# A change to a kernel

A Trainium2 kernel in raw Bass. Each change is traced through the code before it is run; then its result is given, and at the end why.

## The inputs

The reference program's inputs, by name, type and shape:

~~~text
x: float32 [3125, 64]
src: int32 [100000]
dst: int32 [100000]
edge_weight: float32 [100000]
L1_gnn_W_self: float32 [64, 64]
L1_gnn_b_self: float32 [64]
L1_gnn_W_neigh: float32 [64, 64]
L1_gnn_b_neigh: float32 [64]
L2_gnn_Wxz: float32 [3, 64, 64]
L2_gnn_bxz: float32 [64]
L2_gnn_Whz: float32 [3, 64, 64]
L2_gnn_bhz: float32 [64]
L2_gnn_Wxr: float32 [3, 64, 64]
L2_gnn_bxr: float32 [64]
L2_gnn_Whr: float32 [3, 64, 64]
L2_gnn_bhr: float32 [64]
L2_gnn_Wxh: float32 [3, 64, 64]
L2_gnn_bxh: float32 [64]
L2_gnn_Whh: float32 [3, 64, 64]
L2_gnn_bhh: float32 [64]
L3_gnn_qTrans: float32 [64, 64]
L3_gnn_kTrans: float32 [64, 64]
L3_gnn_vTrans: float32 [64, 64]
~~~

## The kernel

This version passes the check below. Parts that the changes do not touch are left out, as marked.

~~~python
from contextlib import ExitStack
import concourse.bass as bass
from concourse import mybir
P = 128
N = 3125
D = 64
E = 100000
HEADS = 4
HD = D // HEADS
T = -(-N // P)
NR = T * P
LAST = N - (T - 1) * P
G = 10
GE = G * P
NG = -(-E // GE)
ECP = NG * G
FULL = E // GE
REST = (E - FULL * GE) // G
CELLS = NR * NR
TILE_CELLS = NR * P
LANDED = 16 * G
ZEROED_AHEAD = 4
LOAD_EVERY = 2
LOADS_FROM = T - ZEROED_AHEAD
assert NG % 2 and LOADS_FROM + LOAD_EVERY * (T - 1) <= NG
PAD = NR - 1
BANK = 512
CHUNKS = [(c, min(BANK, NR - c)) for c in range(0, NR, BANK)]
PAIRS = T // 2
NPROP = 6
KEPT = 5
STREAMED = T - KEPT
# ... lines 33 to 35 left out
RING = 5
VW = 32
# ... lines 38 to 47 left out
def gnn_layers(nc, x, src, dst, edge_weight, W_self, b_self, W_neigh, b_neigh,
               Wxz, bxz, bhz, Wxh, bxh, bhh, qTrans, kTrans, vTrans, out):
    with ExitStack() as ctx:
        def sb(name, shape, dt, c=ctx):
            return c.enter_context(nc.sbuf_tensor(name, shape, dt))
        table = nc.dram_tensor("table", [CELLS + GE, 2], F32, kind="Internal").ap()
        keys_dram = nc.dram_tensor("keys_dram", [NG, P * G], F32, kind="Internal").ap()
        weights_dram = nc.dram_tensor("weights_dram", [NR, NR], F32, kind="Internal").ap()
# ... lines 56 to 61 stand in the diff
            "deg_out": sb("deg_out", [P, T], F32),
            "w_self": sb("w_self", [D + 1, D], F32),
# ... lines 64 to 70 left out
        with ExitStack() as c:
            build_matrices(nc, c, k, sb, table, keys_dram, weights_dram, counts_dram, x, src, dst, edge_weight,
                           W_self, b_self, W_neigh, b_neigh, Wxz, bxz, bhz, Wxh, bxh, bhh, qTrans, kTrans, vTrans)
        with ExitStack() as c:
            propagating_layers(nc, c, k, sb, weights_dram, counts_dram)
        with ExitStack() as c:
            attention_layer(nc, c, k, sb, counts_dram, out)
def build_matrices(nc, c, k, sb, table, keys_dram, weights_dram, counts_dram, x, src, dst, edge_weight,
                   W_self, b_self, W_neigh, b_neigh, Wxz, bxz, bhz, Wxh, bxh, bhh, qTrans, kTrans, vTrans):
    def sem(name):
        return c.enter_context(nc.semaphore(name))
    ZEROS = 2 * NR // 4
    src_i, dst_i = sb("src_i", [P, ECP], I32, c), sb("dst_i", [P, ECP], I32, c)
    w_e = sb("w_e", [P, ECP], F32, c)
    partition = sb("partition", [P, G], F32, c)
    keys = sb("keys", [P, ECP], F32, c)
# ... lines 87 to 93 stand in the diff
    zero_bf = sb("zero_bf", [1, P], BF16, c)
    ones_f = sb("ones_f", [P, P], F32, c)
# ... lines 96 to 102 left out
    schedule = sb("schedule", [1, 2, T], F32, c)
    load_at = sb("load_at", [1, T + 1], F32, c)
# ... lines 105 to 111 stand in the diff
    is_row, is_tile = sb("is_row", [P, 2, G, P], BF16, c), sb("is_tile", [P, 2, G, T], BF16, c)
    first_rel = sb("first_rel", [P, 2, G], F32, c)
    cell = sb("cell", [P, 2, G], U32, c)
    amount = sb("amount", [P, 2, G, 2], F32, c)
    cells = sb("cells", [P, T, P, 2], F32, c)
    w_tile, c_tile = sb("w_tile", [P, 2, T, P], F32, c), sb("c_tile", [P, 2, T, P], F32, c)
    deg_parts = sb("deg_parts", [P, T, T], F32, c)
    neigh_in = sb("neigh_in", [D, 2, D], F32, c)
    self_in = sb("self_in", [D, D], F32, c)
    bias_in = sb("bias_in", [D + 1, 3 * D], F32, c)
# ... lines 122 to 129 stand in the diff
    dve_step, pool_step, turned_copied = sem("dve_step"), sem("pool_step"), sem("turned_copied")
    keys_ready, keys_stored = sem("keys_ready"), sem("keys_stored")
    extremes_ready, extremes_turned = sem("extremes_ready"), sem("extremes_turned")
    needs_ready, group_started = sem("needs_ready"), sem("group_started")
    row_landed = [sem(f"row_landed{b}") for b in range(2)]
    compared, equal_ready = sem("compared"), sem("equal_ready")
    totals_ready, cells_ready = sem("totals_ready"), sem("cells_ready")
    scattered, group_taken = sem("scattered"), sem("group_taken")
# ... lines 138 to 156 stand in the diff
                     (self_in[:], W_self), (neigh_in[:, 0], W_neigh), (neigh_in[:, 1], W_neigh),
                     (k["qk"][:, 0:D], qTrans), (k["qk"][:, D:2 * D], kTrans), (k["v"][:], vTrans)]
            for g, w in enumerate((Wxz, Wxh)):
                cols = slice(g * D, (g + 1) * D)
                small += [(k["cheb0"][0:D, cols], w[0]), (cheb2_in[:, cols], w[2])]
                for half in range(2):
                    rows = slice(half * D, (half + 1) * D)
                    small += [(k["cheb1"][rows, cols], w[1]), (k["cheb2"][rows, cols], w[2])]
            for to, frm in small:
                sp.dma_start(to, frm).then_inc(small_landed, 16)
            row = slice(D, D + 1)
            for to, frm in ((k["w_self"][row, :], b_self), (bias_in[row, 0:D], b_neigh),
                            (k["cheb0"][row, 0:D], bxz), (bias_in[row, D:2 * D], bhz),
                            (k["cheb0"][row, D:2 * D], bxh), (bias_in[row, 2 * D:3 * D], bhh)):
                sp.dma_start(to, frm.rearrange("(a f) -> a f", a=1)).then_inc(small_landed, 16)
            sp.wait_ge(keys_ready, 1)
            sp.dma_start(keys_dram.rearrange("g (p j) -> p g j", j=G),
                         keys[:].rearrange("p (g j) -> p g j", j=G)).then_inc(keys_stored, 16)
            sp.wait_ge(keys_stored, 16)
            def load_row(g, b):
                sp.dma_start(key_row[:, b, :], keys_dram[bass.ds(g, 1), :].to_broadcast([P, GE])
                             ).then_inc(row_landed[b], 16)
            for b in range(2):
                load_row(b, b)
            with sp.Fori(1, NG // 2) as i:
                for b in range(2):
                    sp.wait_ge(compared, 2 * i - 1 + b)
                    load_row(2 * i + b, b)
            sp.wait_ge(compared, NG - 2)
            load_row(NG - 1, 0)
# ... lines 187 to 192 stand in the diff
            def zero_tile(t):
                for quarter in range(4):
                    cols = slice(quarter * ZEROS, (quarter + 1) * ZEROS)
                    act.dma_start(blocks[bass.ds(t, 1), :, cols].rearrange("a p c -> (a p) c"), zeros[:]
                                  ).then_inc(quarter_zeroed, 16)
                act.wait_ge(quarter_zeroed, 64 * t + 64)
                act.sem_inc(tiles_zeroed, 1)
            for t in range(2):
                zero_tile(t)
            act.wait_ge(turned_ready, 1)
            nc.scalar.copy(k["w_neigh"][:], turned[:, 0, 0:D]).then_inc(turned_copied, 1)
            nc.scalar.copy(k["w_self"][0:D, :], turned[0:D, 0, D:2 * D]).then_inc(turned_copied, 1)
            act.wait_ge(needs_ready, 4)
            for t in range(2, ZEROED_AHEAD):
                zero_tile(t)
            with act.Fori(ZEROED_AHEAD, T) as t:
                start = act.value_load(zero_need[0:1, bass.ds(t, 1)], min_val=1, max_val=T)
                act.wait_ge(group_started, start)
                zero_tile(t)
            whole = table[0:CELLS].rearrange("(d s p c) two -> d p s (c two)", d=T, p=P, c=P)
            for b in range(2):
                act.sem_inc(stored[b], 32)
            def load(t):
                need = act.value_load(load_need[0:1, bass.ds(t, 1)], min_val=LANDED, max_val=LANDED * NG)
                act.wait_ge(scattered, need)
                act.dma_start(cells[:].rearrange("p s c two -> p s (c two)"),
                              whole[bass.ds(t, 1)].rearrange("a p s c -> (a p) s c")).then_inc(cells_landed, 16)
            def split(t, b, n):
                act.wait_ge(cells_landed, 16 * t + 16)
                act.wait_ge(stored[b], 32 * n + 32)
                for s in range(T):
                    ins = nc.scalar.activation(w_tile[:, b, s], cells[:, s, :, 0], ACT.Copy,
                                               accum_out=deg_parts[:, s, bass.ds(t, 1)])
                ins.then_inc(w_split, 1)
                nc.scalar.copy(c_tile[:, b], cells[:, :, :, 1]).then_inc(c_split, 1)
            def store(t, b):
                start = act.value_load(store_need[0:1, bass.ds(t, 1)], min_val=LANDED, max_val=LANDED * NG)
                act.wait_ge(scattered, start)
# ... lines 231 to 250 stand in the diff
            steps = [0]
            def link(ins):
                steps[0] += 1
                ins.then_inc(dve_step, 1)
                dve.wait_ge(dve_step, steps[0])
            nc.vector.memset(src_i[:], PAD).then_inc(edges_cleared, 1)
            nc.vector.memset(dst_i[:], PAD).then_inc(edges_cleared, 1)
            nc.vector.memset(w_e[:], 0.0).then_inc(edges_cleared, 1)
            nc.vector.memset(zeros[:], 0.0).then_inc(zeros_ready, 1)
            nc.vector.memset(k["x"][:, T - 1, :], 0.0).then_inc(small_cleared, 1)
            nc.vector.memset(ones_bf[:], 1.0).then_inc(small_cleared, 1)
# ... lines 262 to 269 stand in the diff
                                           ).then_inc(keys_ready, 1)
            dve.wait_ge(keys_ready, 1)
            link(nc.vector.tensor_scalar(dst_i[:], dst_i[:], P - 1, None, ALU.bitwise_and))
# ... lines 273 to 278 stand in the diff
            link(nc.vector.tensor_tensor(w_e[:], w_e[:], parts[:, :, 1], ALU.subtract))
            link(nc.vector.tensor_copy(parts[:, :, 2], w_e[:]))
# ... lines 281 to 287 stand in the diff
            dve.wait_ge(pool_step, 8)
            nc.vector.tensor_scalar(uses[:, 1], tiles_iota[0:NG, :], group_extremes[:, 0:1], group_less[0:NG, :],
# ... lines 290 to 293 left out
            nc.vector.tensor_scalar(zeroed_need[:], turned[0:1, 1, 0:NG], 1.0, None, ALU.add).then_inc(needs_ready, 1)
# ... lines 295 to 297 left out
            link(nc.vector.tensor_scalar(schedule[:, 0], tiles_iota[0:1, :], float(LOAD_EVERY * LANDED),
                                         float(LOADS_FROM * LANDED), ALU.mult, ALU.add))
            link(nc.vector.tensor_scalar(schedule[:, 1], tiles_iota[0:1, :], float(1 - ZEROED_AHEAD), None, ALU.add))
            link(nc.vector.memset(load_at[:, T:T + 1], float(NG * LANDED)))
# ... lines 302 to 307 stand in the diff
                                           ALU.add, ALU.min).then_inc(needs_ready, 1)
            def compare(g, b, landed):
                dve.wait_ge(row_landed[b], landed)
                for j in range(G):
                    ins = nc.vector.tensor_scalar(equal[b][:, j * GE:(j + 1) * GE], key_row[:, b, :],
                                                  keys[:, bass.ds(g * G + j, 1)], None, ALU.is_equal)
                ins.then_inc(compared, 1)
                edges = bass.ds(g * G, G)
                nc.vector.tensor_copy(parts_g[:, b], parts[:, edges, :])
                nc.vector.tensor_tensor(keys_rel[:, b], keys[:, edges], dummy[:], ALU.subtract)
                nc.vector.tensor_tensor(is_row[:, b], rows_iota[:].unsqueeze(1).to_broadcast([P, G, P]),
                                        dst_i[:, edges].unsqueeze(2).to_broadcast([P, G, P]), ALU.is_equal)
# ... lines 320 to 322 left out
                diagonal = equal[b][:].rearrange("p (j r) -> p j r", j=G)[:, :, 0:GE:G]
# ... lines 324 to 326 left out
            def choose_cells(g, b):
                dve.wait_ge(totals_ready, g + 1)
                sums = totals[:, b, 0:8 * G].rearrange("p (j c) -> p j c", c=8)
                nc.vector.scalar_tensor_tensor(first_rel[:, b], sums[:, :, 4], 0.0, keys_rel[:, b],
                                               ALU.is_equal, ALU.mult).then_inc(firsts_ready, 1)
                dve.wait_ge(firsts_ready, g + 1)
                nc.vector.tensor_reduce(amount[:, b, :, 0], sums[:, :, 0:3], AX.X, ALU.add)
                nc.vector.tensor_copy(amount[:, b, :, 1], sums[:, :, 3]).then_inc(totals_free, 1)
                nc.vector.tensor_tensor(cell[:, b], first_rel[:, b], dummy[:], ALU.add).then_inc(cells_ready, 1)
# ... lines 336 to 339 left out
            with dve.Fori(1, NG // 2) as i:
# ... lines 341 to 350 left out
            row = slice(D, D + 1)
            link(nc.vector.tensor_tensor(k["cheb0"][0:D, :], k["cheb0"][0:D, :], cheb2_in[:], ALU.subtract))
            link(nc.vector.tensor_scalar(k["cheb2"][:], k["cheb2"][:], 2.0, None, ALU.mult))
# ... lines 354 to 360 stand in the diff
            pe.wait_ge(small_landed, 16 * SMALL)
# ... lines 362 to 369 left out
            for n in range(2):
                ins = nc.tensor.transpose(turned[0:T, 1, (n + 1) * P:(n + 1) * P + NG], uses[:, n],
                                          k["ident"][0:NG, 0:NG])
            ins.then_inc(extremes_turned, 1)
            pe.wait_ge(extremes_ready, 3)
            pe.wait_ge(needs_ready, 1)
            for n in range(2):
                ins = nc.tensor.matmul(turned[0:1, 1, n * P:n * P + T], tile_uses[:, n:n + 1], k["ident"][0:T, 0:T],
                                       start=True, stop=True, skip_group_check=True)
            ins.then_inc(extremes_turned, 1)
            nc.tensor.matmul(degrees[:, 0:T], zero_bf[:], zero_bf[:, 0:T], start=True, stop=False, skip_group_check=True)
            def add_up(g, b):
                pe.wait_ge(totals_free, g + 1)
                pe.wait_ge(equal_ready, g + 1)
                by_column = equal[b][:, 0:G * GE].rearrange("p (j q m) -> p j m q", j=G, m=G)
# ... lines 385 to 395 stand in the diff
                ins.then_inc(totals_ready, 1)
            with pe.Fori(0, NG // 2) as i:
# ... lines 398 to 401 left out
        def _(pool):
# ... lines 403 to 416 left out
            nc.gpsimd.iota(landed_count[:], pattern=[[1, 1]], base=LANDED, channel_multiplier=LANDED,
# ... lines 418 to 426 left out
            pool.wait_ge(needs_ready, 4)
            pool.wait_ge(dummies_zeroed, 16)
            def scatter(g, b):
# ... lines 430 to 433 left out
                for j in range(G):
                    nc.gpsimd.indirect_dma_start(
                        out=table, out_offset=bass.IndirectOffsetOnAxis(ap=cell[:, b, j:j + 1], axis=0),
                        in_=amount[:, b, j, :], in_offset=None, compute_op=ALU.add).then_inc(scattered, 16)
# ... lines 438 to 440 left out
            pool.wait_ge(scattered, LANDED)
            scatter(1, 1)
            with pool.Fori(1, NG // 2) as i:
                for b in range(2):
                    pool.wait_ge(cells_ready, 2 * i + b + 1)
                    pool.wait_ge(scattered, (2 * i + b) * LANDED)
                    scatter(2 * i + b, b)
            pool.wait_ge(cells_ready, NG)
            pool.wait_ge(scattered, (NG - 1) * LANDED)
            scatter(NG - 1, 0)
            pool.wait_ge(scattered, LANDED * NG)
def layer_norm(nc, dve, link, x, h, centred, stat, var_ready, std_ready, layer):
    whole = [P, T, D]
    link(nc.vector.tensor_reduce(stat[:, 0], x[:], AX.X, ALU.add))
    link(nc.vector.tensor_scalar(stat[:, 0], stat[:, 0], 1.0 / D, None, ALU.mult))
    link(nc.vector.tensor_tensor(centred[:], x[:], stat[:, 0].unsqueeze(2).to_broadcast(whole), ALU.subtract))
    link(nc.vector.tensor_tensor(h[:], centred[:], centred[:], ALU.mult))
    link(nc.vector.tensor_reduce(stat[:, 1], h[:], AX.X, ALU.add))
    nc.vector.tensor_scalar(stat[:, 1], stat[:, 1], 1.0 / D, EPS, ALU.mult, ALU.add).then_inc(var_ready, 1)
    dve.wait_ge(std_ready, layer + 1)
    link(nc.vector.reciprocal(stat[:, 0], stat[:, 2]))
    link(nc.vector.tensor_tensor(centred[:], centred[:], stat[:, 0].unsqueeze(2).to_broadcast(whole), ALU.mult))
    link(nc.vector.tensor_scalar(h[:], centred[:], 0.0, None, ALU.max))
def propagating_layers(nc, c, k, sb, weights_dram, counts_dram):
# ... lines 465 to 472 stand in the diff
    y_t = sb("y_t", [P, 2, NR], F32, c)
    tiles = sb("tiles", [P, 2, 2, NR], F32, c)
    resident = sb("resident", [P, KEPT, NR], F32, c)
# ... lines 476 to 479 left out
    banks = c.enter_context(nc.psum_tensor("banks", [P, 8, BANK], F32))
# ... lines 481 to 483 left out
    order = {name: n for n, name in enumerate(stages)}
    banks_filled, banks_read = sem("banks_filled"), sem("banks_read")
    consts_set, dve_step = sem("consts_set"), sem("dve_step_c")
    var_ready, std_ready = sem("var_ready"), sem("std_ready")
# ... lines 488 to 494 left out
    resident_landed, resident_used = sem("resident_landed"), sem("resident_used")
    USES = STREAMED // 4
    with nc.Block() as block:
        @block.sync
# ... lines 499 to 515 stand in the diff
                act.wait_ge(var_ready, layer + 1)
                nc.scalar.activation(stat[:, 2], stat[:, 1], ACT.Sqrt).then_inc(std_ready, 1)
            def copy_banks(stage, to, rows):
                act.wait_ge(banks_filled, order[stage] + 1)
                for n, (c0, w) in enumerate(CHUNKS):
                    ins = nc.scalar.copy(to[rows, c0:c0 + w], banks[rows, n, 0:w])
                ins.then_inc(banks_read, 1)
            def feed(prop):
                act.wait_ge(xs_ready, prop + 1)
                with act.Fori(0, USES) as i:
                    for b in range(2):
                        act.wait_ge(slot_free[b][1], USES * prop + i + 1)
                        nc.scalar.copy(xs_pair[:, b], xs[:, bass.ds(4 * i + 2 * b, 2), :]).then_inc(pair_ready[b], 1)
# ... lines 529 to 541 stand in the diff
            act.wait_ge(gate_ready, 1)
            nc.scalar.activation(tmp[:], gate[:, :, 0:D], ACT.Sigmoid, scale=-1.0).then_inc(gate_done, 1)
            nc.scalar.activation(h[:], gate[:, :, D:2 * D], ACT.Tanh).then_inc(gate_done, 1)
        @block.vector
        def _(dve):
            steps = [0]
            def link(ins):
                steps[0] += 1
                ins.then_inc(dve_step, 1)
                dve.wait_ge(dve_step, steps[0])
            def nodes_of(stage, width=D, bank=0):
                dve.wait_ge(banks_filled, order[stage] + 1)
                return flat[:, bank * BANK:bank * BANK + T * width].rearrange("p (t f) -> p t f", f=width)
# ... lines 555 to 561 stand in the diff
            link(nc.vector.tensor_tensor(clipped[:, 1], clipped[:, 1], scale[:, INV], ALU.max))
            nc.vector.tensor_scalar(clipped[:, 0], k["deg_in"][:], 1.0, None, ALU.max).then_inc(deg_ready, 1)
# ... lines 564 to 567 left out
            link(nc.vector.tensor_tensor(scale[:, DIS], scale[:, DIS], scale[:, ROOT], ALU.mult))
            link(nc.vector.tensor_scalar(scale[:, NDIS], scale[:, DIS], -1.0, None, ALU.mult))
# ... lines 570 to 577 stand in the diff
                    nc.vector.tensor_tensor(xs[:], y, per_node(TWICE), ALU.mult).then_inc(xs_ready, 1)
                nc.vector.tensor_tensor(tmp[:], y, per_node(DINV), ALU.mult).then_inc(banks_read, 1)
# ... lines 580 to 586 stand in the diff
            link(nc.vector.tensor_tensor(x[:], own, x[:], ALU.add))
# ... lines 588 to 594 stand in the diff
            nc.vector.tensor_tensor(xs[:], y, per_node(TWICE), ALU.mult).then_inc(banks_read, 1)
            dve.wait_ge(banks_read, order["nodes4"] + 1)
# ... lines 597 to 601 left out
            nc.vector.tensor_tensor(gate[:], gate[:], own, ALU.add).then_inc(gate_ready, 1)
            dve.wait_ge(gate_done, 2)
            link(nc.vector.tensor_tensor(acc[:], tmp[:], h[:], ALU.mult))
            link(nc.vector.tensor_tensor(x[:], x[:], acc[:], ALU.add))
        @block.tensor
        def _(pe):
# ... lines 608 to 610 left out
            def product(prop, turn=None):
                begin(f"sums{prop}")
                for n, (c0, w) in enumerate(CHUNKS):
                    nc.tensor.matmul(banks[:, n, 0:w], zero_row[:, 0:P], zero_row[:, 0:w], start=True, stop=False,
                                     skip_group_check=True)
                def add(half, n, c0, w, features, tile):
                    return nc.tensor.matmul(banks[half * D:half * D + D, n, 0:w], features, tile[:, c0:c0 + w],
                                            start=False, stop=True, skip_group_check=True)
                def streamed(i):
                    for b in range(2):
                        pe.wait_ge(pair_ready[b], USES * prop + i + 1)
                        for f in range(2):
                            pe.wait_ge(tiles_landed[b][f], 16 * USES * prop + 16 * i + 16)
                            for n in range(ENDS[f], ENDS[f + 1]):
                                for half in range(2):
                                    ins = add(half, n, *CHUNKS[n], xs_pair[:, b, half], tiles[:, b, half])
                            ins.then_inc(slot_free[b][f], 1)
                for t in range(0, KEPT, 2):
                    streamed(t // 2)
                    if t == 0:
                        pe.wait_ge(resident_landed, 16 * (prop // 3 + 1))
                    for n, (c0, w) in enumerate(CHUNKS):
                        for half in range(min(2, KEPT - t)):
                            ins = add(half, n, c0, w, xs[:, STREAMED + t + half], resident[:, t + half])
                ins.then_inc(resident_used, 1)
                with pe.Fori(-(-KEPT // 2), USES) as i:
                    streamed(i)
                pe.wait_ge(slot_free[1][1], USES * prop + USES + 1)
                nc.tensor.matmul(banks[0:1, 7, 0:1], zero_row[:, 0:1], zero_row[:, 0:1], start=True, stop=True,
                                 skip_group_check=True).then_inc(banks_filled, 1)
            def by_nodes(stage, terms, width, bank=0, last=True):
                for t in range(T):
                    to = flat[:, bank * BANK + t * width:bank * BANK + (t + 1) * width]
                    for n, (lhs, rhs) in enumerate(terms):
                        ins = nc.tensor.matmul(to, lhs[:, t * P:(t + 1) * P], rhs, start=(n == 0),
                                               stop=(n == len(terms) - 1), skip_group_check=True)
                if last:
                    ins.then_inc(banks_filled, 1)
            def turn(layer, ready):
                begin(f"turn{layer}")
                pe.wait_ge(xs_ready, ready)
                for t in range(T):
                    ins = nc.tensor.transpose(flat[0:D, t * P:(t + 1) * P], h[:, t, :], k["ident"][:])
                ins.then_inc(banks_filled, 1)
# ... lines 655 to 661 stand in the diff
                by_nodes(f"nodes{prop}", [(y_t[:, 0], k["fold"][:])], D)
            turn(1, 4)
            product(3)
            begin("linear3")
            by_nodes("linear3", [(h_t, k["w_self"][:])], D, last=False)
# ... lines 667 to 675 left out
            by_nodes("gate_self", [(h_t, k["cheb0"][:])], 2 * D)
def attention_layer(nc, c, k, sb, counts_dram, out):
    def sem(name):
# ... lines 679 to 686 stand in the diff
    q6, k6 = sb("q6", [NPART * HD, HEADS, NR], BF16, c), sb("k6", [NPART * HD, HEADS, NR], BF16, c)
    v_all = sb("v_all", [P, T, HEADS, VW], F32, c)
# ... lines 689 to 695 left out
    banks = c.enter_context(nc.psum_tensor("banks_d", [P, 8, BANK], F32))
# ... lines 697 to 699 left out
    dve_step, consts_set = sem("dve_step_d"), sem("consts_set_d")
    var_ready, std_ready = sem("var_ready_d"), sem("std_ready_d")
# ... lines 702 to 713 left out
    USES = T // RING
    def over_tiles(eng, c_reg, body):
        with eng.Fori(0, T // RING) as i:
            for j in range(RING):
                body(RING * i + j, j, c_reg * USES + i, c_reg * T + RING * i + j)
    def over_chunks(eng, chunk):
        with eng.Fori(0, SC) as ci:
            chunk(ci, 4)
        chunk(SC, T - 4 * SC)
    low, high = slice(0, 2), slice(2, 4)
    LOOPED = (T - 2) // RING * RING
    with nc.Block() as block:
        @block.sync
        def _(sp):
            for n in range(3):
                sp.wait_ge(parts_ready, n + 1)
                sp.dma_start(parts_dram[n].rearrange("w h d n -> (w h d) n"), part[:, n]).then_inc(parts_stored, 16)
            sp.wait_ge(parts_stored, 48)
            for n in range(NPART):
                rows = slice(n * HD, (n + 1) * HD)
                sp.dma_start(q6[rows], parts_dram[QPART[n], 0].rearrange("h d n -> d h n")).then_inc(rows_placed, 16)
                sp.dma_start(k6[rows], parts_dram[KPART[n], 1].rearrange("h d n -> d h n")).then_inc(rows_placed, 16)
            blocks = counts_dram.rearrange("(s p) d -> p s d", p=P)
            def chunk(ci, width):
                def load(t, j, n, u):
                    sp.wait_ge(counts_turned, u + 1)
                    sp.dma_start(count[:, j, 0:width], blocks[:, bass.ds(4 * ci, width), bass.ds(t * P, P)]
                                 ).then_inc(count_landed[j], 16)
                over_tiles(sp, ci, load)
            over_chunks(sp, chunk)
            sp.wait_ge(out_ready, 1)
            sp.dma_start(out[0:(T - 1) * P].rearrange("(t p) f -> p t f", p=P), tmp[:, 0:T - 1]).then_inc(out_stored, 16)
            sp.dma_start(out[(T - 1) * P:N], tmp[0:LAST, T - 1]).then_inc(out_stored, 16)
            sp.wait_ge(out_stored, 32)
        @block.scalar
        def _(act):
            act.wait_ge(var_ready, 1)
            nc.scalar.activation(stat[:, 2], stat[:, 1], ACT.Sqrt).then_inc(std_ready, 1)
            act.wait_ge(turned, 1)
            for n, (c0, w) in enumerate(CHUNKS):
                nc.scalar.copy(h_t[:, c0:c0 + w], banks[0:D, n, 0:w]).then_inc(h_t_ready, 1)
            for n, (c0, w) in enumerate(CHUNKS):
                act.wait_ge(qk_ready, n + 1)
                ins = nc.scalar.copy(qk_t[:, c0:c0 + w], banks[:, n, 0:w])
            ins.then_inc(qk_copied, 1)
            act.wait_ge(consts_set, 2)
            nc.scalar.activation(stat[:, 0, 0:1], shift[:, 1:2], ACT.Exp)
            for f in range(2):
                act.sem_inc(scores_read[f], 1)
            def chunk(ci, width):
                W = width * P
# ... lines 765 to 777 left out
        def _(dve):
            steps = [0]
            def link(ins):
                steps[0] += 1
                ins.then_inc(dve_step, 1)
                dve.wait_ge(dve_step, steps[0])
            layer_norm(nc, dve, link, x, h, tmp, stat, var_ready, std_ready, 0)
            dve.sem_inc(h_ready, 1)
            nc.vector.memset(zero_row[:], 0.0).then_inc(consts_set, 1)
            nc.vector.memset(shift[:, 0:1], CLIP)
            nc.vector.memset(shift[:, 1:2], -CLIP).then_inc(consts_set, 1)
# ... lines 789 to 801 left out
            def weigher(ci, width):
                W = width * P
# ... lines 804 to 815 left out
                def turn(i, first):
                    for j in range(first, RING):
                        weigh(RING * i + j, j, ci * USES + i, ci * T + RING * i + j)
# ... lines 819 to 821 left out
                def first():
                    weigh(0, 0, ci * USES, ci * T)
                def others():
                    turn(0, 1)
                    with dve.Fori(1, USES) as i:
# ... lines 827 to 835 left out
            with dve.Fori(0, SC - 1) as ci:
# ... lines 837 to 841 left out
            link(nc.vector.tensor_scalar(den[:], o[:, :, :, HD], 1e-8, None, ALU.add))
            link(nc.vector.reciprocal(den[:], den[:]))
            link(nc.vector.tensor_tensor(tmp[:].rearrange("p t (h f) -> p (t h) f", h=HEADS),
# ... lines 845 to 847 left out
            nc.vector.tensor_tensor(tmp[:], tmp[:], x[:], ALU.add).then_inc(out_ready, 1)
        @block.tensor
        def _(pe):
            pe.wait_ge(h_ready, 1)
            for t in range(T):
                ins = nc.tensor.transpose(flat[0:D, t * P:(t + 1) * P], h[:, t, :], k["ident"][:])
            ins.then_inc(turned, 1)
            for n, (c0, w) in enumerate(CHUNKS):
                pe.wait_ge(h_t_ready, n + 1)
                nc.tensor.matmul(banks[:, n, 0:w], k["qk"][:], h_t[:, c0:c0 + w], start=True, stop=True
                                 ).then_inc(qk_ready, 1)
            pe.wait_ge(qk_copied, 1)
            for t in range(T):
                ins = nc.tensor.matmul(flat[:, t * D:(t + 1) * D], h_t[:, t * P:(t + 1) * P], k["v"][:], start=True,
                                       stop=True, skip_group_check=True)
            ins.then_inc(v_made, 1)
            pe.wait_ge(v_copied, 1)
            pe.wait_ge(consts_set, 2)
# ... lines 866 to 868 left out
            def steps(ci, width):
                W = width * P
                def score(t, j, n, u):
                    for hd in range(HEADS):
# ... lines 873 to 875 left out
                        ins = nc.tensor.matmul(scores[:, hd, 0:W], k6[:, hd, bass.ds(t * P, P)],
                                               q6[:, hd, bass.ds(ci * BANK, W)], start=True, stop=True)
                        if hd % 2:
                            ins.then_inc(scored[f], 1)
                    pe.wait_ge(count_landed[j], 16 * n + 16)
                    pe.wait_ge(weighted, u + 1)
                    for s in range(width):
                        ins = nc.tensor.transpose(count_t[j % 3][:, s * P:(s + 1) * P], count[:, j, s, :], k["ident"][:])
                    ins.then_inc(counts_turned, 1)
                def add_values(j, u):
                    pe.wait_ge(weighted, u + 3)
                    for hd in range(HEADS):
                        ins = nc.tensor.matmul(acc[hd * VW:(hd + 1) * VW, 0:W], v_tile[:, j, hd * VW:(hd + 1) * VW],
                                               att[:, j, hd, 0:W], start=False, stop=True, skip_group_check=True)
                    ins.then_inc(values_added, 1)
                def step(t, j, n):
                    score(t, j, ci * USES + n, ci * T + t)
                    add_values((j - 2) % RING, ci * T + t - 2)
                def scores_of(t):
                    score(t, t, ci * USES, ci * T + t)
                def tiles():
                    pe.wait_ge(acc_read, ci + 1)
                    nc.tensor.matmul(acc[:, 0:W], zero_row[:, 0:P], zero_row[:, 0:W], start=True, stop=False,
                                     skip_group_check=True)
# ... lines 900 to 923 left out
            for t in range(T):
                ins = nc.tensor.transpose(flat[:, t * P:(t + 1) * P], o_t[:, t * P:(t + 1) * P], k["ident"][:])
            ins.then_inc(nodes_ready, 1)
# ... lines 927 to 944 left out
~~~

## The check

Each version is built for the chip and then run in the instruction-level simulator with its race detector on. The run must end, and the outputs must be finite and agree with the reference within bounds. A version can fail by a data race, a semaphore race, a deadlock, NaN or inf, wrong values, a read of memory that it has not written, or a refusal by the build. The simulator fills memory that was never written with NaN and refuses most reads of bytes that still belong to an earlier tile.

## Change 1, to the kernel above

~~~diff
--- before.py
+++ after.py
@@ -56,6 +56,8 @@
         counts_dram = nc.dram_tensor("counts_dram", [NR, NR], F32, kind="Internal").ap()
         k = {
             "x": sb("x_nodes", [P, T, D], F32),
+            "h": sb("h", [P, T, D], F32),
+            "stat": sb("stat", [P, 3, T], F32),
             "ident": sb("ident", [P, P], F32),
             "fold": sb("fold", [P, D], F32),
             "deg_in": sb("deg_in", [P, T], F32),
@@ -87,7 +89,7 @@
     keys_rel = sb("keys_rel", [P, 2, G], F32, c)
     dst_tile = sb("dst_tile", [P, ECP], I32, c)
     dummy = sb("dummy_cell", [P, G], F32, c)
-    parts = sb("parts", [P, ECP, 10], BF16, c)
+    parts = sb("parts", [P, ECP, 5], BF16, c)
     zeros = sb("zeros", [P, ZEROS], F32, c)
     earlier = sb("earlier", [P, P], BF16, c)
     ones_bf = sb("ones_bf", [P, P], BF16, c)
@@ -105,7 +107,7 @@
     zeroed_need = sb("zeroed_need", [1, NG], I32, c)
     zero_need, load_need = sb("zero_need", [1, T], I32, c), sb("load_need", [1, T], I32, c)
     store_need = sb("store_need", [1, T], I32, c)
-    parts_g = sb("parts_g", [P, 2, G, 10], BF16, c)
+    parts_g = sb("parts_g", [P, 2, G, 5], BF16, c)
     key_row = sb("key_row", [P, 2, GE], F32, c)
     equal = [sb(f"equal{b}", [P, G * (GE + 1)], BF16, c) for b in range(2)]
     equal_earlier = sb("equal_earlier", [P, 2, G, P], BF16, c)
@@ -122,8 +124,10 @@
     cheb2_in = sb("cheb2_in", [D, 2 * D], F32, c)
     totals = c.enter_context(nc.psum_tensor("totals", [P, 2, BANK], F32))
     turned = c.enter_context(nc.psum_tensor("turned", [P, 2, BANK], F32))
+    centred = key_row[:].rearrange("p b r -> p (b r)")[:, 0:T * D].rearrange("p (t f) -> p t f", f=D)
     degrees = c.enter_context(nc.psum_tensor("degrees", [P, BANK], F32))
     edges_cleared, edges_landed = sem("edges_cleared"), sem("edges_landed")
+    weights_landed = sem("weights_landed")
     zeros_ready, dummies_zeroed, tiles_zeroed = sem("zeros_ready"), sem("dummies_zeroed"), sem("tiles_zeroed")
     quarter_zeroed = sem("quarter_zeroed")
     small_cleared, small_landed = sem("small_cleared"), sem("small_landed")
@@ -138,19 +142,20 @@
     turned_ready = sem("turned_ready")
     firsts_ready, totals_free = sem("firsts_ready"), sem("totals_free")
     cells_landed, w_split, c_split = sem("cells_landed"), sem("w_split"), sem("c_split")
+    var_ready, std_ready = sem("var_ready_a"), sem("std_ready_a")
     stored = [sem(f"tiles_stored{b}") for b in range(2)]
-    def edge_dmas(sp, tile, dram):
+    def edge_dmas(sp, tile, dram, landed):
         sp.dma_start(tile[:, 0:FULL * G].rearrange("p (g j) -> p g j", j=G),
-                     dram[0:FULL * GE].rearrange("(g p j) -> p g j", p=P, j=G)).then_inc(edges_landed, 16)
+                     dram[0:FULL * GE].rearrange("(g p j) -> p g j", p=P, j=G)).then_inc(landed, 16)
         sp.dma_start(tile[0:REST, FULL * G:ECP],
-                     dram[FULL * GE:E].rearrange("(p j) -> p j", j=G)).then_inc(edges_landed, 16)
+                     dram[FULL * GE:E].rearrange("(p j) -> p j", j=G)).then_inc(landed, 16)
     with nc.Block() as block:
         @block.sync
         def _(sp):
             sp.wait_ge(edges_cleared, 3)
-            edge_dmas(sp, src_i, src)
-            edge_dmas(sp, dst_i, dst)
-            edge_dmas(sp, w_e, edge_weight)
+            edge_dmas(sp, src_i, src, edges_landed)
+            edge_dmas(sp, dst_i, dst, edges_landed)
+            edge_dmas(sp, w_e, edge_weight, weights_landed)
             sp.wait_ge(small_cleared, 3)
             small = [(k["x"][:, 0:T - 1, :], x[0:(T - 1) * P].rearrange("(t p) f -> p t f", p=P)),
                      (k["x"][0:LAST, T - 1, :], x[(T - 1) * P:N]),
@@ -187,6 +192,7 @@
         @block.scalar
         def _(act):
             act.wait_ge(zeros_ready, 1)
+            act.wait_ge(row_landed[1], 16)
             blocks = table[0:CELLS].rearrange("(t p c) two -> t p (c two)", p=P, c=NR)
             act.dma_start(table[CELLS:CELLS + GE].rearrange("(p j) two -> p (j two)", p=P),
                           zeros[:, 0:2 * G]).then_inc(dummies_zeroed, 16)
@@ -231,20 +237,44 @@
                 for matrix, tile in ((weights_dram, w_tile), (counts_dram, c_tile)):
                     act.dma_start(matrix.rearrange("(s p) d -> p s d", p=P)[:, :, bass.ds(t * P, P)], tile[:, b]
                                   ).then_inc(stored[b], 16)
+            def split_done(t):
+                act.wait_ge(w_split, t + 1)
+                act.wait_ge(c_split, t + 1)
             load(0)
             split(0, 0, 0)
-            with act.Fori(0, PAIRS) as i:
+            with act.Fori(0, PAIRS - 1) as i:
                 for b in range(2):
                     t = 2 * i + b
-                    act.wait_ge(w_split, t + 1)
-                    act.wait_ge(c_split, t + 1)
+                    split_done(t)
                     load(t + 1)
                     store(t, b)
                     split(t + 1, 1 - b, i + b)
-            act.wait_ge(w_split, T)
-            act.wait_ge(c_split, T)
-            store(T - 1, 0)
-            act.wait_ge(stored[0], 32 * (PAIRS + 2))
+            split_done(T - 3)
+            load(T - 2)
+            store(T - 3, 0)
+            split(T - 2, 1, PAIRS - 1)
+            split_done(T - 2)
+            store(T - 2, 1)
+            act.wait_ge(scattered, LANDED * NG)
+            halves = (slice(0, PAIRS), slice(PAIRS, T))
+            for half in halves:
+                act.dma_start(cells[:, half].rearrange("p s c two -> p s (c two)"),
+                              whole[T - 1, :, half]).then_inc(cells_landed, 16)
+            act.wait_ge(stored[0], 32 * PAIRS + 32)
+            for f, half in enumerate(halves):
+                act.wait_ge(cells_landed, 16 * (T + f))
+                for s in range(half.start, half.stop):
+                    ins = nc.scalar.activation(w_tile[:, 0, s], cells[:, s, :, 0], ACT.Copy,
+                                               accum_out=deg_parts[:, s, T - 1:T])
+                ins.then_inc(w_split, 1)
+                nc.scalar.copy(c_tile[:, 0, half], cells[:, half, :, 1]).then_inc(c_split, 1)
+                split_done(T - 1 + f)
+                for matrix, tile in ((weights_dram, w_tile), (counts_dram, c_tile)):
+                    act.dma_start(matrix.rearrange("(s p) d -> p s d", p=P)[:, half, (T - 1) * P:T * P], tile[:, 0, half]
+                                  ).then_inc(stored[0], 16)
+            act.wait_ge(var_ready, 1)
+            nc.scalar.activation(k["stat"][:, 2], k["stat"][:, 1], ACT.Sqrt).then_inc(std_ready, 1)
+            act.wait_ge(stored[0], 32 * (PAIRS + 3))
             act.wait_ge(stored[1], 32 * (PAIRS + 1))
         @block.vector
         def _(dve):
@@ -262,8 +292,7 @@
             nc.vector.memset(zero_bf[:], 0.0).then_inc(small_cleared, 1)
             link(nc.vector.memset(ones_f[:], 1.0))
             link(nc.vector.memset(parts[:, :, 4:5], 1.0))
-            link(nc.vector.memset(parts[:, :, 9:10], 0.0))
-            dve.wait_ge(edges_landed, 16 * 6)
+            dve.wait_ge(edges_landed, 16 * 4)
             link(nc.vector.tensor_scalar(dst_tile[:], dst_i[:], P.bit_length() - 1, None, ALU.logical_shift_right))
             link(nc.vector.scalar_tensor_tensor(keys[:], src_i[:], float(P), dst_i[:], ALU.mult, ALU.add))
             nc.vector.scalar_tensor_tensor(keys[:], dst_tile[:], float(TILE_CELLS - P), keys[:], ALU.mult, ALU.add
@@ -273,6 +302,7 @@
             of_groups = dst_tile[:].rearrange("p (g j) -> p g j", j=G)
             nc.vector.tensor_reduce(extremes[:, 0], of_groups, AX.X, ALU.max)
             nc.vector.tensor_reduce(extremes[:, 1], of_groups, AX.X, ALU.min).then_inc(extremes_ready, 1)
+            dve.wait_ge(weights_landed, 16 * 2)
             link(nc.vector.tensor_copy(parts[:, :, 0], w_e[:]))
             link(nc.vector.tensor_tensor(w_e[:], w_e[:], parts[:, :, 0], ALU.subtract))
             link(nc.vector.tensor_copy(parts[:, :, 1], w_e[:]))
@@ -281,7 +311,6 @@
             dve.wait_ge(pool_step, 2)
             link(nc.vector.memset(parts[:, 0:FULL * G, 3:4], 1.0))
             link(nc.vector.tensor_scalar(parts[:, FULL * G:ECP, 3], partition[:], float(REST), None, ALU.is_lt))
-            link(nc.vector.tensor_copy(parts[:, :, 5:9], parts[:, :, 0:4]))
             dve.wait_ge(extremes_turned, 1)
             nc.vector.tensor_reduce(group_extremes[:, 0:1], turned[0:NG, 1, 0:P], AX.X, ALU.max)
             link(nc.vector.tensor_reduce(group_extremes[:, 1:2], turned[0:NG, 1, P:2 * P], AX.X, ALU.min))
@@ -302,6 +331,7 @@
             dve.wait_ge(extremes_turned, 3)
             link(nc.vector.tensor_tensor(load_at[:, 0:T], turned[0:1, 1, 0:T], schedule[:, 0], ALU.max))
             nc.vector.tensor_copy(load_need[:], load_at[:, 0:T]).then_inc(needs_ready, 1)
+            link(nc.vector.tensor_scalar(load_at[:, T - 1:T], load_at[:, T - 1:T], float(-2 * LANDED), None, ALU.add))
             nc.vector.tensor_scalar(store_need[:], load_at[:, 1:T + 1], float(LANDED), float(NG * LANDED),
                                     ALU.add, ALU.min).then_inc(needs_ready, 1)
             nc.vector.scalar_tensor_tensor(zero_need[:], turned[0:1, 1, P:P + T], float(NG + 1), schedule[:, 1],
@@ -354,7 +384,8 @@
             link(nc.vector.tensor_tensor(k["w_self"][row, :], k["w_self"][row, :], bias_in[row, 0:D], ALU.add))
             link(nc.vector.tensor_tensor(k["cheb0"][row, :], k["cheb0"][row, :], bias_in[row, D:3 * D], ALU.add))
             link(nc.vector.tensor_copy(k["deg_in"][:], degrees[:, 0:T]))
-            dve.wait_ge(w_split, T)
+            layer_norm(nc, dve, link, k["x"], k["h"], centred, k["stat"], var_ready, std_ready, 0)
+            dve.wait_ge(w_split, T + 1)
             link(nc.vector.tensor_reduce(k["deg_out"][:], deg_parts[:], AX.X, ALU.add))
         @block.tensor
         def _(pe):
@@ -385,11 +416,11 @@
                 for m in range(G):
                     sums = totals[:, b, 8 * m:8 * m + 5]
                     for j in range(G):
-                        flagged = 0 if j < m else 5
-                        nc.tensor.matmul(sums, by_column[:, j, m, :], parts_g[:, b, j, flagged:flagged + 5],
-                                         start=(j == 0), stop=False, skip_group_check=True)
+                        cols = 5 if j < m else 4
+                        nc.tensor.matmul(sums[:, 0:cols], by_column[:, j, m, :], parts_g[:, b, j, 0:cols],
+                                         start=(j == 0), stop=(j == G - 1), skip_group_check=True)
                     nc.tensor.matmul(sums[:, 4:5], equal_earlier[:, b, m, :], ones_bf[:, 0:1],
-                                     start=False, stop=True, skip_group_check=True)
+                                     start=(m == 0), stop=True, skip_group_check=True)
                 for j in range(G):
                     ins = nc.tensor.matmul(degrees[:, 0:T], is_row[:, b, j, :], is_tile[:, b, j, :], start=False,
                                            stop=True, skip_group_check=True)
@@ -465,8 +496,8 @@
     def sem(name):
         return c.enter_context(nc.semaphore(name))
     x = k["x"]
-    h, xs, tmp = sb("h", [P, T, D], F32, c), sb("xs", [P, T, D], F32, c), sb("tmp", [P, T, D], F32, c)
-    stat = sb("stat", [P, 3, T], F32, c)
+    h, stat = k["h"], k["stat"]
+    xs, tmp = sb("xs", [P, T, D], F32, c), sb("tmp", [P, T, D], F32, c)
     acc = sb("acc", [P, T, D], F32, c)
     gate = sb("gate", [P, T, 2 * D], F32, c)
     h_t = sb("h_t", [D + 1, NR], F32, c)
@@ -499,17 +530,20 @@
         def _(sp):
             for prop in range(NPROP):
                 matrix = (counts_dram if prop < 3 else weights_dram).rearrange("(t p) d -> p t d", p=P)
-                if prop in (0, 3):
-                    if prop:
-                        sp.wait_ge(resident_used, prop)
-                    sp.dma_start(resident[:], matrix[:, STREAMED:T, :]).then_inc(resident_landed, 16)
-                with sp.Fori(0, USES) as i:
+                def stream(i):
                     for b in range(2):
                         for f in range(2):
                             cols = slice(CHUNKS[ENDS[f]][0], sum(CHUNKS[ENDS[f + 1] - 1]))
                             sp.wait_ge(slot_free[b][f], USES * prop + i + 1)
                             sp.dma_start(tiles[:, b, :, cols], matrix[:, bass.ds(4 * i + 2 * b, 2), cols]
                                          ).then_inc(tiles_landed[b][f], 16)
+                stream(0)
+                if prop in (0, 3):
+                    if prop:
+                        sp.wait_ge(resident_used, prop)
+                    sp.dma_start(resident[:], matrix[:, STREAMED:T, :]).then_inc(resident_landed, 16)
+                with sp.Fori(1, USES) as i:
+                    stream(i)
         @block.scalar
         def _(act):
             def root(layer):
@@ -529,13 +563,12 @@
                 copy_banks(f"sums{prop}", y_t[:, 1 if prop == 5 else 0], slice(0, P))
             act.wait_ge(deg_ready, 1)
             nc.scalar.activation(scale[:, DINV:DIS + 1], clipped[:], ACT.Sqrt).then_inc(root_ready, 1)
-            root(0)
             for prop in range(3):
                 feed(prop)
-            root(1)
+            root(0)
             copy_banks("turn1", h_t, slice(0, D))
             feed(3)
-            root(2)
+            root(1)
             copy_banks("turn2", h_t, slice(0, D))
             feed(4)
             feed(5)
@@ -555,7 +588,6 @@
             def per_node(n, width=D):
                 return scale[:, n].unsqueeze(2).to_broadcast([P, T, width])
             nc.vector.memset(zero_row[:], 0.0).then_inc(consts_set, 1)
-            nc.vector.memset(h_t[D:D + 1, :], 1.0).then_inc(consts_set, 1)
             link(nc.vector.tensor_scalar(scale[:, ROOT], k["deg_out"][:], 0.0, None, ALU.is_gt))
             link(nc.vector.tensor_tensor(clipped[:, 1], k["deg_out"][:], scale[:, ROOT], ALU.mult))
             link(nc.vector.tensor_scalar(scale[:, INV], scale[:, ROOT], -1.0, 1.0, ALU.mult, ALU.add))
@@ -570,8 +602,8 @@
             link(nc.vector.tensor_scalar(scale[:, ROOT], k["deg_in"][:], 0.0, None, ALU.is_gt))
             link(nc.vector.tensor_tensor(scale[:, DINV], scale[:, DINV], scale[:, ROOT], ALU.mult))
             link(nc.vector.tensor_tensor(scale[:, TWICE], scale[:, DINV], scale[:, DINV], ALU.mult))
-            layer_norm(nc, dve, link, x, h, tmp, stat, var_ready, std_ready, 0)
             nc.vector.tensor_tensor(xs[:], h[:], per_node(DINV), ALU.mult).then_inc(xs_ready, 1)
+            link(nc.vector.memset(h_t[D:D + 1, :], 1.0))
             for prop in range(3):
                 y = nodes_of(f"nodes{prop}")
                 if prop < 2:
@@ -580,7 +612,7 @@
                 dve.wait_ge(banks_read, order[f"nodes{prop}"] + 1)
                 link(nc.vector.tensor_tensor(acc[:], acc[:] if prop else h[:], tmp[:], ALU.add))
             link(nc.vector.scalar_tensor_tensor(x[:], acc[:], 0.25, x[:], ALU.mult, ALU.add))
-            layer_norm(nc, dve, link, x, h, tmp, stat, var_ready, std_ready, 1)
+            layer_norm(nc, dve, link, x, h, tmp, stat, var_ready, std_ready, 0)
             nc.vector.tensor_copy(xs[:], h[:]).then_inc(xs_ready, 1)
             own = nodes_of("linear3", bank=0)
             near = nodes_of("linear3", bank=4)
@@ -588,7 +620,7 @@
             nc.vector.tensor_tensor(tmp[:], near, per_node(INV), ALU.mult).then_inc(banks_read, 1)
             dve.wait_ge(banks_read, order["linear3"] + 1)
             link(nc.vector.tensor_tensor(x[:], x[:], tmp[:], ALU.add))
-            layer_norm(nc, dve, link, x, h, tmp, stat, var_ready, std_ready, 2)
+            layer_norm(nc, dve, link, x, h, tmp, stat, var_ready, std_ready, 1)
             nc.vector.tensor_tensor(xs[:], h[:], per_node(DIS), ALU.mult).then_inc(xs_ready, 1)
             link(nc.vector.tensor_tensor(scale[:, TWICE], scale[:, DIS], scale[:, NDIS], ALU.mult))
             y = nodes_of("nodes4")
@@ -655,7 +687,7 @@
             for b in range(2):
                 for f in range(2):
                     pe.sem_inc(slot_free[b][f], 1)
-            pe.wait_ge(consts_set, 2)
+            pe.wait_ge(consts_set, 1)
             for prop in range(3):
                 product(prop)
                 begin(f"nodes{prop}")
@@ -679,8 +711,7 @@
         return c.enter_context(nc.semaphore(name))
     parts_dram = nc.dram_tensor("parts_dram", [3, 2, HEADS, HD, NR], BF16, kind="Internal").ap()
     x = k["x"]
-    h, tmp = sb("h_d", [P, T, D], F32, c), sb("tmp_d", [P, T, D], F32, c)
-    stat = sb("stat_d", [P, 3, T], F32, c)
+    h, stat, tmp = k["h"], k["stat"], sb("tmp_d", [P, T, D], F32, c)
     h_t = sb("h_t_d", [D, NR], F32, c)
     qk_t = sb("qk_t", [P, NR], F32, c)
     part = sb("qk_part", [P, 3, NR], BF16, c)
~~~

### Trace

1. The hunks, in order.
 - (a) `h`, `stat` move into `k`.
 - (b) `parts` and `parts_g` go from width 10 to 5.
 - (c) `centred` is a view of `key_row`; new `weights_landed`, `var_ready_a`, `std_ready_a`.
 - (d) `edge_dmas` takes a semaphore.
 - (e) ACT waits `row_landed[1]` before zeroing.
 - (f) The loop over split tiles ends one pair earlier. Tile 24 is loaded, split and stored in two halves over `cells`, `w_tile`, `c_tile`, `cells_landed`, `w_split`, `c_split`, `stored[0]`. A Sqrt follows.
 - (g) DVE waits 64 on `edges_landed`, then 32 on `weights_landed`; two `parts` fills go.
 - (h) `load_at[T-1]` is lowered before `store_need`.
 - (i) First `layer_norm` moves to the build phase; `w_split` wait is T + 1.
 - (j) `add_up` uses 5 or 4 columns in the `totals` banks.
 - (k) SP issues `stream(0)` before `resident`.
 - (l) Roots renumbered, `h_t` ones row moved, `consts_set` wait 1.
 - (m) Attention reuses `h`, `stat`.

2. Constants: T = 25, NR = 3200, NG = 79, ECP = 790, PAIRS = 12, LANDED = 160, FULL = 78, USES = 5. SBUF in the build phase: `h` 6400 B and `stat` 300 B are added; `parts` loses 7900 B and `parts_g` 200 B. The phase shrinks by 1400 B, and the later phases only move their tensors.

3. Edge loads. Four DMAs (src, dst) give 64 and two (weights) give 32. `dve.wait_ge(edges_landed, 16 * 4)` and `dve.wait_ge(weights_landed, 16 * 2)` are both full totals. The first printed read of loaded `w_e` is `tensor_copy(parts[:, :, 0], w_e[:])`, after the second wait.

4. Can `act.wait_ge(row_landed[1], 16)` close a cycle? `load_row(1, 1)` needs `keys_ready` and `keys_stored`, which need edge DMAs, and `small_cleared`, incremented by DVE memsets. No printed line there waits for ACT. The second increment on `row_landed[1]` needs `compared` from a DVE that itself waited for 16, so only the first load meets this wait. Closed.

5. Flag sums. At m = 0 every j takes 4 columns, with start at j = 0. Column 4 is then begun by `start=(m == 0)` on the `equal_earlier` product. By the Trainium skill's PSUM page that start clears the bank's bits but not its data, and columns 0 to 3 of m = 0 are already finished. At m = 1, j = 0 writes five columns with start, j = 1 to 9 write four, and `equal_earlier` adds to column 4. At m = 9, j = 0 to 8 feed column 4. The old columns 5 to 8 were copies and column 9 was zero, so the sums are equal. `degrees` is another bank.

6. `load_at[24]` is at least (24 * 2 + 21) * 160 = 11040. Lowered by 320 and raised by 160, `store_need[23]` is at least 10880, inside `value_load`'s bounds. `load_need` was copied beforehand by the same in-order engine, and tile 24 no longer uses `load_need[24]`: it waits `scattered` 12640.

7. ACT loop. `Fori(0, 11)` stores t = 0 to 21 and splits through t = 22. At i = 0 and b = 1 the split of t = 2 waits `stored[0]` 64, which is 32 + 32. At i = 5 and b = 0 the split of t = 11 waits `stored[1]` 192, five stores plus the start. At i = 10 and b = 1 the split of t = 22 waits `stored[0]` 384. `split(23, 1, 11)` waits `stored[1]` 384: 32 plus eleven stores. After store 22, `stored[0]` is 32 + 12 * 32 = 416, and the new wait is 32 * 12 + 32 = 416. Final values are 416 + 64 = 480 = 32 * 15, and 416 = 32 * 13. `w_split` is 24 before the halves, 25 and 26 after. DVE's T + 1 agrees.

8. `cells_landed`. Loads 0 to 23 are each waited for before the next, leaving 24 * 16 = 384. Then both halves are issued with no wait between:
 `for half in halves: act.dma_start(cells[:, half]..., whole[T - 1, :, half]).then_inc(cells_landed, 16)`.
 The destinations are free, because `split_done(T - 2)` came first. The waits are `16 * (T + f)`: 400, then 416. Is 400 proof that the first half has landed? Each DMA adds its 16 piecewise from up to 16 engines. With both in flight, 8 from the first and 8 from the second already make 400. The Trainium skill's DMA page states this hazard: two DMAs in flight sharing one semaphore let an early wait pass on the later one's increments, and completion is not FIFO per issuing engine. Being on one ACT queue gives no order.

9. Does something between the issue and the wait order them? Only `act.wait_ge(stored[0], 32 * PAIRS + 32)` stands there, and it counts older stores. The next instruction is the activation reading `cells[:, s, :, 0]` for s = 0 to 11, the first half's destination. Nothing else proves that data present, so the 400 wait can be met by different increments and the read under it is unordered. The 416 wait is the full total and sound.

10. Is this shape used elsewhere in the printed code? `quarter_zeroed` waits 64t + 64, all four quarters; `stored` waits whole pairs; `row_landed`, `tiles_landed` and `count_landed` have one semaphore per slot; `parts_stored` waits 48 of 48; `scattered` waits whole groups. None waits on part of several outstanding DMAs, so no printed line closes the question.

11. Early `layer_norm`. `centred` takes 25 * 64 = 1600 of `key_row`'s 2560 floats. The last row loads were waited for by `compare`, and the reads are earlier on DVE and covered by the `link` waits that stand between them and the write of `centred`. ACT reaches `var_ready` after the halves, which need `scattered` but not the norm, so there is no cycle. `k["x"]` comes from small DMAs; DVE's wait for them is among left-out lines. The neighbouring `cheb0` arithmetic reads DMAs on the same semaphore.

12. Propagation. SP's `stream(0)` at prop 3 needs `slot_free` 16, which is 1 + 15 after three products. It then waits `resident_used` 3, from the finished product. PE uses slot i = 0 before `resident_landed` 32, so neither blocks. `xs` reads `k["h"]`, finished in the previous block. The ones row is linked before the fourth `xs_ready`, which `turn(1, 4)` waits for before `linear3` reads `h_t`. Two norms use layers 0 and 1, matching `root(0)` and `root(1)`. `consts_set` now has one increment and a wait of 1.

13. Weighing. Counts, space, PSUM flags and the moved norm hold. The one fault is the shared `cells_landed` with a wait at 400 while two DMAs are outstanding. It exists on every schedule, since both are issued back to back. It is first a semaphore race, with the data race on `cells[:, 0:12]` as its consequence. The forecast is a report of a semaphore race at the first half's wait.

Verdict before the run: it fails with a semaphore race (chance of passing: 8 in 100).

### Result

The version failed with a data race.

~~~text
RaceCondition: Single-core race (core 0)
WRITE(load_at) without proper synchronization with prior op READ(load_at) which is DVE instruction #34, but this WRITE is only synchronized with DVE instructions through #33.
Prior Instruction I-870 : DVE TensorCopy wait:S[dve_step]>=17 out=[dt.int32@load_need_set:[[25, 1], [1, 25]]] in=[dt.float32@load_at_set:[[26, 1], [1, 25]]]  update:S[needs_ready]++1
Current Instruction I-871 : DVE TensorScalarPtr out=[dt.float32@load_at_set+24:[[26, 1], [1, 1]]] in=[dt.float32@load_at_set+24:[[26, 1], [1, 1]], -320] op0=AluOpType.add reverse0=False op1=AluOpType.bypass reverse1=False apply_transpose=False is_tensor_scalar_addr=False is_scalar_tensor_tensor=False is_tensor_tensor_scan=False negate_second_output=False  update:S[dve_step]++1
~~~

## Why change 1 failed

Another version passed the same check. Against the failing version (the hunks that bear on the fault; 2 others are left out):

~~~diff
--- before.py
+++ after.py
@@ -141,6 +141,7 @@
     scattered, group_taken = sem("scattered"), sem("group_taken")
     turned_ready = sem("turned_ready")
     firsts_ready, totals_free = sem("firsts_ready"), sem("totals_free")
+    half_landed = [sem(f"half_landed{f}") for f in range(2)]
     cells_landed, w_split, c_split = sem("cells_landed"), sem("w_split"), sem("c_split")
     var_ready, std_ready = sem("var_ready_a"), sem("std_ready_a")
     stored = [sem(f"tiles_stored{b}") for b in range(2)]
@@ -257,12 +256,12 @@
             store(T - 2, 1)
             act.wait_ge(scattered, LANDED * NG)
             halves = (slice(0, PAIRS), slice(PAIRS, T))
-            for half in halves:
+            for f, half in enumerate(halves):
                 act.dma_start(cells[:, half].rearrange("p s c two -> p s (c two)"),
-                              whole[T - 1, :, half]).then_inc(cells_landed, 16)
+                              whole[T - 1, :, half]).then_inc(half_landed[f], 16)
             act.wait_ge(stored[0], 32 * PAIRS + 32)
             for f, half in enumerate(halves):
-                act.wait_ge(cells_landed, 16 * (T + f))
+                act.wait_ge(half_landed[f], 16)
                 for s in range(half.start, half.stop):
                     ins = nc.scalar.activation(w_tile[:, 0, s], cells[:, s, :, 0], ACT.Copy,
                                                accum_out=deg_parts[:, s, T - 1:T])
@@ -331,6 +330,7 @@
             dve.wait_ge(extremes_turned, 3)
             link(nc.vector.tensor_tensor(load_at[:, 0:T], turned[0:1, 1, 0:T], schedule[:, 0], ALU.max))
             nc.vector.tensor_copy(load_need[:], load_at[:, 0:T]).then_inc(needs_ready, 1)
+            dve.wait_ge(needs_ready, 2)
             link(nc.vector.tensor_scalar(load_at[:, T - 1:T], load_at[:, T - 1:T], float(-2 * LANDED), None, ALU.add))
             nc.vector.tensor_scalar(store_need[:], load_at[:, 1:T + 1], float(LANDED), float(NG * LANDED),
                                     ALU.add, ALU.min).then_inc(needs_ready, 1)
~~~

The message names two DVE instructions. `nc.vector.tensor_copy(load_need[:], load_at[:, 0:T])` (I-870) reads all 25 elements and increments only `needs_ready`. The added `link(nc.vector.tensor_scalar(load_at[:, T - 1:T], ...))` (I-871) follows with no wait and writes element 24 of the same tensor. `link` waits after its own instruction, so the last wait before I-871, `dve_step` at 17, covers instructions through #33, not the read at #34. As the message puts it, this write must be synchronized with the earlier read even though both are on one engine. Before the change only reads of `load_at` followed the copy, so nothing needed ordering.

The repair's `dve.wait_ge(needs_ready, 2)` orders them. The first increment is from `zeroed_need`, the second from I-870, both on DVE in program order, so 2 proves the read finished. This is a cure.

On a chip the pair does no harm that the printed code can show. The Trainium skill's VectorE page measures a stale same-engine read-after-write. But the only shared element feeds `load_need[24]`, and `load(t)` is called for tiles 0 to 23 only; tile 24 waits for `scattered` at `LANDED * NG`.

The trace in hindsight. Step 6 met the fault and closed it wrongly: "`load_need` was copied beforehand by the same in-order engine". It took issue order on DVE as completion, without asking which wait stood between the copy and the in-place write. The printed lines showed it: the copy ends in `.then_inc(needs_ready, 1)`, not `link`, and the next instruction writes `load_at[:, T - 1:T]`. Its bounds arithmetic (11040, then 10880) is right.

Steps 8 and 9 found a second hazard: two DMAs on `cells_landed` with a wait at 400. The Trainium skill's DMA page supports it, and it would matter on a chip. No run shows it, because this run stopped at the DVE pair. The passing version does not have it: `half_landed[f]` gives each half its own semaphore and a wait of 16. Step 13's "The one fault" is false, and its ranking missed that the DVE pair comes during set-up, long before tile 24.

To carry over. When a change inserts an in-place write into a chain of waited Vector instructions, check that the instruction just before it, if it reads those bytes, is itself waited for or followed by an explicit drain before the write; here the `needs_ready` increment, which the engine does not wait for before the write, left this checker seeing an unordered write after read.
